# A change to a kernel

A Trainium2 kernel in raw Bass. Each change is traced through the code before it is run; then its result is given, and at the end why.

## The inputs

From the reference program:

~~~python
kernel_name = 'mk_gnn_preln_d4_gnn_r8_b7fc9b'
~~~

The reference program's inputs, by name, type and shape:

~~~text
x: float32 [384, 1024]
src: int32 [6144]
dst: int32 [6144]
edge_type_5: int32 [6144]
edge_weight: float32 [6144]
L0_gnn_edge_type_weights: float32 [4]
L0_gnn_wq: float32 [1024, 1024]
L0_gnn_bq: float32 [1024]
L0_gnn_wk: float32 [1024, 1024]
L0_gnn_bk: float32 [1024]
L0_gnn_wv: float32 [1024, 1024]
L0_gnn_bv: float32 [1024]
L0_gnn_wiq: float32 [1024, 1024]
L0_gnn_biq: float32 [1024]
L0_gnn_wik: float32 [1024, 1024]
L0_gnn_bik: float32 [1024]
L0_gnn_wiv: float32 [1024, 1024]
L0_gnn_biv: float32 [1024]
L0_gnn_wo: float32 [1024, 1024]
L0_gnn_bo: float32 [1024]
L1_gnn_W1: float32 [1024, 1500]
L1_gnn_b1: float32 [1500]
L1_gnn_W2: float32 [1500, 1024]
L1_gnn_b2: float32 [1024]
L2_gnn_W_self0: float32 [1024, 1024]
L2_gnn_W_neigh0: float32 [1024, 1024]
L2_gnn_b0: float32 [1024]
L2_gnn_W_self1: float32 [1024, 1024]
L2_gnn_W_neigh1: float32 [1024, 1024]
L2_gnn_b1: float32 [1024]
L3_gnn_bias: float32 [1024]
~~~

## The kernel

This version passes the check below. Parts that the changes do not touch are left out, as marked.

~~~python
from contextlib import ExitStack
import concourse.bass as bass
from concourse import mybir
ALU = mybir.AluOpType
ACT = mybir.ActivationFunctionType
F32 = mybir.dt.float32
F32R = mybir.dt.float32r
I32 = mybir.dt.int32
BF16 = mybir.dt.bfloat16
F16 = mybir.dt.float16
P = 128
BANK = 512
# ... lines 13 to 18 left out
def gnn_stack(nc, x, src, dst, etype, eweight, etw, wq, bq, wk, bk, wv, bv, wiq, biq, wik, bik, wiv, biv,
              wo, bo, w1, b1, w2, b2, wself0, wneigh0, sb0, wself1, wneigh1, sb1, b3, out):
    N, F = x.shape
    NT, KT = N // P, F // P
    E = src.shape[0]
    G = E // P
    MID = w1.shape[1]
    MT = -(-MID // P)
# ... lines 27 to 31 left out
    SLOTS = 4
    AHEAD = 3
    assert G * GROUP_BITS + LOWEST < 254 and E % P == 0 and N == NT * P and D == 64 and KT == 8
    with ExitStack() as ctx:
# ... lines 36 to 39 left out
        x_sb = sb("x_sb", [P, NT, F])
# ... lines 41 to 45 left out
        raw = sb("raw", [P, SLOTS, F])
        ring_hi, ring_lo = (sb(f"ring_{n}", [P, SLOTS, F], F32R) for n in ("hi", "lo"))
# ... lines 48 to 59 left out
        ident = sb("ident", [P, P])
        later = sb("later", [P, P])
        ones = sb("ones", [P, P], F32R)
        ROWS = dict(q=0, iq=8, k=16, ik=24, v=32, iv=40, mid=48, s0=48 + MT)
        NB = ROWS["s0"] + KT
        bias_rows = sb("bias_rows", [NB, P])
# ... lines 66 to 74 left out
        rstd = sb("rstd", [P, NT])
        nshift = sb("nshift", [P, NT])
# ... lines 77 to 82 left out
        ps = ctx.enter_context(nc.psum_tensor("ps", [P, 8, BANK], F32))
        tmp_n = tmp[:, :].rearrange("p (t f) -> p t f", t=NT)
# ... lines 85 to 91 left out
        k2 = [d_act[:, j * NT * F:(j + 1) * NT * F].rearrange("p (k n) -> p k n", n=N) for j in range(2)]
        m_t = [t[:, 0:MT * N].rearrange("p (k n) -> p k n", n=N) for t in (c_act, d_act)]
        stage_i = mask[0:G, :, :].rearrange("p t n -> p (t n)").bitcast(I32)
        stage = wedge[0:G, :, :].rearrange("p t n -> p (t n)")
        prob_tiles = [tmp[:, j * NT * N:(j + 1) * NT * N] for j in range(2)] + [
            hot[:, :, :, :].rearrange("p s j n -> p (s j n)")[:, 0:2 * NT * N].bitcast(F32)]
        FILL_TILES = [[b[:, j * N:(j + 1) * N] for b in bufs for j in range(n)] + [spare[:, 0:N], spare[:, N:2 * N]]
                      for bufs, n in (((d_act,), 2 * KT), ((a_hi, a_lo), KT))]
        mask_i = mask[:, :, :].bitcast(I32)
        keyeq = wedge[:, 2, 0:P]
# ... lines 102 to 107 stand in the diff
            return buf[0:LASTM if u == U_S0 - 1 else P, u % SLOTS, :]
        def prob(h, t, c=slice(0, N)):
            return prob_tiles[h % AHEAD][:, t * N + c.start:t * N + c.stop]
        def stat(buf, h, t=None):
            c = h % AHEAD * NT
            return buf[:, c:c + NT] if t is None else buf[:, c + t:c + t + 1]
        def wait_normed(eng, n, t):
            if t < NORM_ACT[n]:
                eng.wait_ge(normed_act, sum(NORM_ACT[:n]) + t + 1)
            else:
                eng.wait_ge(normed_dve, n * NT - sum(NORM_ACT[:n + 1]) + t + 1)
        def pair_out(i, t):
            return ps[:, 4 + (i * NT + t) % 4, 0:PAIR]
        def last_turn(t):
# ... lines 122 to 127 stand in the diff
        CONSTS = 10
        PARTS = [(t, slice(c, c + BANK)) for c in range(0, F, BANK) for t in range(NT)]
        PAIR = 2 * P
        PAIRS = KT // 2
        TURN_BANKS = ((6, 7, 5), (5, 3, 7))
        NORM_ACT = (2, 1, 2, NT)
        FILL = 6
        G2 = G - 2 * FILL
        assert G % SLOTS == 0 and G2 % SLOTS == 0
        GU = BANK // P
# ... lines 138 to 140 left out
        TURNED = [wq, wiq, wk, wik, wv, wiv, wo]
        U_W1 = len(TURNED) * KT
        U_W2 = U_W1 + MT
# ... lines 144 to 147 left out
        assert all(u % SLOTS == 0 for u in (U_W1, U_W2, U_S0, U_N1, U_S1, U_END))
        x_in = [sem(f"x_in{t}") for t in range(NT)]
        ids_in = sem("ids_in")
        bias_in = sem("bias_in")
# ... lines 152 to 154 left out
        landed = [sem(f"landed{s}") for s in range(SLOTS)]
        consts = sem("consts")
        turned_up = sem("turned_up")
        w_hi = sem("w_hi")
        w_lo = sem("w_lo")
        w_used = sem("w_used")
# ... lines 161 to 225 left out
        z_up = sem("z_up")
        z_hi = sem("z_hi")
        z_lo = sem("z_lo")
        s_up = sem("s_up")
        s_added = sem("s_added")
        h_up = sem("h_up")
        f_up = sem("f_up")
        block = ctx.enter_context(nc.Block())
        @block.sync
        def _(sp_):
# ... lines 236 to 256 stand in the diff
            def free_raw(u):
                if isinstance(u, int) and u >= U_W1 + SLOTS:
                    eng.wait_ge(w_hi, u - 3)
                    eng.wait_ge(w_lo, u - 3)
                else:
# ... lines 262 to 273 stand in the diff
                free_raw(u)
                eng.dma_start(raw[:, s, :].rearrange("p (k c) -> p k c", c=P)[:, :, 0:width],
                              w[:, o * P:o * P + width].rearrange("(k p) c -> p k c", p=P)).then_inc(landed[s], 16)
            def load_rows(w, k, u):
                s = u % SLOTS
                rows = min(P, w.shape[0] - k * P)
                free_raw(u)
                eng.dma_start(raw[0:rows, s, :], w[k * P:k * P + rows, :]).then_inc(landed[s], 16)
            for o in range(MT):
                load_cols(w1, o, U_W1 + o)
# ... lines 284 to 299 left out
            for t in range(NT):
                eng.wait_ge(xb_ready, 3 * NT + 2 * t + 2)
                eng.dma_start(out[t * P:(t + 1) * P, N:F], x_sb[:, t, N:F]).then_inc(out_done, 16)
            for t in range(NT):
                eng.wait_ge(x4_ready, t + 1)
                eng.dma_start(out[t * P:(t + 1) * P, 0:N], x_sb[:, t, 0:N]).then_inc(out_done, 16)
            eng.wait_ge(out_done, 2 * 16 * NT)
        @block.gpsimd
        def _(eng):
            eng.memset(bias_rows[:, :], 0.0).then_inc(consts, 1)
            eng.iota(iota_i[:, 0:P], pattern=[[1, P]], base=0, channel_multiplier=-1).then_inc(consts, 1)
            eng.wait_ge(consts, 2)
            eng.tensor_scalar(ident[:, :], iota_i[:, 0:P], 0.0, None, ALU.is_equal).then_inc(consts, 1)
# ... lines 313 to 327 left out
            def fill_rows(chunk):
                for j in range(FILL):
# ... lines 330 to 332 left out
                    eng.tensor_scalar(rows[1], iota[:, :], idx[:, 0, g:g + 1], as32(wt_hi[:, g:g + 1]),
# ... lines 334 to 336 left out
            def add_row(n):
                eng.wait_ge(brow_in, 16 * (n + 1))
                for t in range(NT):
                    wait_normed(eng, n, t)
                    eng.tensor_tensor(x_sb[:, t, :], x_sb[:, t, :], brow, ALU.add).then_inc(xb_ready, 1)
# ... lines 342 to 345 left out
            eng.tensor_tensor(sp[:, 1, :], sp[:, 3, :], sp[:, 1, :], ALU.subtract).then_inc(soft_step, 1)
# ... lines 347 to 377 left out
            for t in range(NT):
                d = adj[:, t, t * P:(t + 1) * P]
                eng.tensor_tensor(d, as32(d), ident[:, :], ALU.add).then_inc(adj_ready, 1)
# ... lines 381 to 383 left out
            eng.wait_ge(w_used, U_W2)
            fill_rows(1)
            eng.wait_ge(h_up, HALF * NT)
            for t in range(NT):
                d = adj[:, t, t * P:(t + 1) * P]
                eng.tensor_tensor(d, as32(d), ident[:, :], ALU.subtract).then_inc(adj_ready, 1)
            add_row(2)
            eng.wait_ge(brow_in, 16 * 4)
            for t in range(NT):
                wait_normed(eng, 3, t)
                for c in (slice(0, N), slice(N, F)):
                    eng.tensor_tensor(x_sb[:, t, c], x_sb[:, t, c], brow[:, c], ALU.add).then_inc(xb_ready, 1)
        @block.scalar
        def _(eng):
            def hi_of_unit(u, s, slot_free=True):
# ... lines 399 to 412 stand in the diff
                    eng.activation(rstd[:, t:t + 1], mv[:, t, 1:2], ACT.Sqrt).then_inc(std_up, 1)
                root(0)
                for t in range(NT):
                    if t + 1 < NT:
                        root(t + 1)
                    if t < NORM_ACT[n]:
                        eng.wait_ge(coef_up, n * NT + t + 1)
                        eng.activation(tmp_n[:, t, :], x_sb[:, t, :], ACT.Identity, scale=rstd[:, t:t + 1],
                                       bias=nshift[:, t:t + 1]).then_inc(normed_act, 1)
            def norms_hi(n, dst):
                for t, c in PARTS:
                    wait_normed(eng, n, t)
                    eng.activation(dst[0][:, t, c], tmp_n[:, t, c], ACT.Relu).then_inc(n_hi, 1)
            def turn_hi(n, tiles, dst):
                banks = TURN_BANKS[n // KT]
                for k in range(tiles):
                    eng.wait_ge(t_up, n + k + 1)
                    b = banks[k % 3]
                    eng.activation(dst[0][:, k:k + 1, :], ps[:, b:b + 1, 0:N], ACT.Relu).then_inc(t_hi, 1)
            norms(0)
            hi_of_unit(0, 0)
            turn_hi(0, KT, a_t)
            hi_of_unit(1, 1)
            eng.wait_ge(turned_small, 1)
            eng.activation(bias[:, :], ps[:, 7, 0:NB], ACT.Copy).then_inc(small_read, 1)
            eng.wait_ge(turned_small, 2)
            eng.activation(idx[:, :, :], ps[:, 6, 0:5 * G].rearrange("p (a g) -> p a g", a=5), ACT.Copy)\
               .then_inc(small_read, 1)
            eng.wait_ge(small_read, 1)
            def weigh(n, s):
                g1 = bass.ds(n, 1)
                if s % 2 == 0:
                    eng.activation(hot_wl[:, s, :], hot[:, s, 2, :], ACT.Copy, scale=wt_lo[:, g1])
                eng.activation(hot_wh[:, s, :], hot[:, s, 2, :], ACT.Copy, scale=as32(wt_hi[:, g1])).then_inc(weighed, 1)
            def edges_out():
# ... lines 448 to 450 left out
                with eng.Fori(1, G2 // SLOTS) as i:
# ... lines 452 to 456 left out
                eng.activation(wedge[:, 1, :], ps[:, WEIGHTS[1], 0:N], ACT.Copy).then_inc(wedge_ready, 1)
# ... lines 458 to 461 left out
            def softplus_steps():
                eng.wait_ge(soft_step, 1)
                eng.activation(sp[:, 1, :], sp[:, 1, :], ACT.Exp, scale=-1.0).then_inc(soft_step, 1)
                eng.wait_ge(soft_step, 2)
                eng.activation(sp[:, 2, :], sp[:, 1, :], ACT.Ln, bias=1.0).then_inc(soft_step, 1)
            def turned_out(L, u, o, s):
                eng.wait_ge(w_used, u + 1)
                src_ = ps[:, 4 + s % 2:5 + s % 2, 0:N]
                row = bass.ds(o + BIAS_COL[L], 1)
                eng.activation(LAYER_OUT[L][0][:, bass.ds(o, 1), :], src_, ACT.Identity,
                               bias=bias[:, row]).then_inc(acc_hi, 1)
            def v_out_hi(i, t):
                if t < NT - 1:
                    eng.wait_ge(v_up, i * (NT - 1) + t + 1)
                else:
                    eng.wait_ge(w_used, 5 * KT + 2 * i + 2)
                eng.activation(v_n[0][:, t, i * PAIR:(i + 1) * PAIR], pair_out(i, t), ACT.Copy).then_inc(v_hi, 1)
# ... lines 479 to 483 left out
            def probs_hi(h, par):
                for j in range(NT):
                    eng.wait_ge(pt_up, h * NT + j + 1)
                    eng.activation(b_t[0][:, par * NT + j, :], ps[:, 3 + j, 0:N], ACT.Copy).then_inc(pt_hi, 1)
            def heads_hi(h, pair, par):
                r = slice(D * par, D * par + D)
                eng.wait_ge(pv_up, h + 1)
                b = ROWS["iv"] + pair
                eng.activation(q2[0][r, bass.ds(pair, 1), :], ps[r, 6 + par:7 + par, 0:N],
                               ACT.Identity, bias=bias[r, b:b + 1]).then_inc(o_hi, 1)
            for L in range(len(TURNED)):
                if L == 6:
                    for h in range(H):
                        if h:
                            heads_hi(h - 1, (h - 1) // 2, (h - 1) % 2)
                        if h + 1 < H:
                            probs_hi(h + 1, (h + 1) % 2)
                        if h + AHEAD < H:
                            exps(h + AHEAD)
                    heads_hi(H - 1, (H - 1) // 2, (H - 1) % 2)
                if L == 2:
                    edges_out()
                    softplus_steps()
                if L == 4:
                    isd_roots()
                if L < 5:
                    with eng.Fori(0, KT // SLOTS) as i:
                        for s in range(SLOTS):
                            hi_of_unit(i * SLOTS + (L * KT + s + 2), (s + 2) % SLOTS)
                            turned_out(L, i * SLOTS + (L * KT + s), i * SLOTS + s, s)
                else:
                    for i in range(PAIRS):
                        for j in range(2):
                            hi_of_unit(L * KT + 2 * i + 2 + j, (2 * i + 2 + j) % SLOTS)
                        if L == 5:
                            for t in range(NT):
                                v_out_hi(i, t)
                                if i == PAIRS - 1:
                                    if t == NT - 1:
                                        probs_hi(0, 0)
                                    exps(t)
            def relu_tile(n, o, u, dst, rows=P):
                eng.wait_ge(w_used, u + 1)
                if n >= SLOTS:
                    eng.wait_ge(m_lo, n - SLOTS + 1)
                b = ROWS["mid"] + o if n < MT else ROWS["s0"] + o
# ... lines 530 to 532 left out
                eng.activation(dst[0][0:rows, o, :], t, ACT.Copy).then_inc(m_hi, 1)
            def aggregated_hi(n, dst):
                for k in range(KT):
                    eng.wait_ge(g_m, n + k + 1)
                    eng.activation(dst[0][:, k, :], tmp_t[:, k, :], ACT.Copy).then_inc(g_hi, 1)
# ... lines 538 to 540 left out
            for o in range(MT):
                relu_tile(o, o, U_W1 + o, m_t, P if o < MT - 1 else LASTM)
                hi_of_unit(U_W1 + o + 2, (o + 2) % SLOTS)
            for k in range(MT):
                hi_of_unit(U_W2 + k + 2, (k + 2) % SLOTS)
            def rows_hi(n, u_last, dst, scaled):
                for half in range(HALF):
                    for t in range(NT):
                        if half * NT + t < HALF * NT - 1:
                            eng.wait_ge(z_up, n + half * NT + t + 1)
                        else:
                            eng.wait_ge(w_used, u_last + 1)
                        d = dst[0][:, t, half * BANK:(half + 1) * BANK]
                        q = ps[:, 2 * t + half, :]
                        scale = col_isd[:, t:t + 1] if scaled else 1.0
                        eng.activation(d, q, ACT.Copy, scale=scale).then_inc(z_hi, 1)
# ... lines 557 to 561 left out
            for o in range(KT):
                hi_of_unit(U_S0 + 2 * o + 2, (2 * o + 2) % SLOTS)
                relu_tile(MT + o, o, U_S0 + 2 * o + 1, k2)
                hi_of_unit(U_S0 + 2 * o + 3, (2 * o + 3) % SLOTS)
            eng.wait_ge(wedge_added, 2 * NT)
            for k in range(NT):
                eng.activation(b_t[0][:, k, :], wedge[:, k, :], ACT.Copy).then_inc(wedge_hi, 1)
            for k in range(KT):
                hi_of_unit(U_N1 + k + 2, (k + 2) % SLOTS)
            rows_hi(HALF * NT - 1, U_S1 - 1, c_n, False)
            for k in range(KT - 2):
                hi_of_unit(U_S1 + k + 2, (k + 2) % SLOTS)
            for t in range(NT):
                n = 3 * NT + t
                eng.wait_ge(var_up, n + 1)
                eng.activation(rstd[:, t:t + 1], mv[:, t, 1:2], ACT.Sqrt).then_inc(std_up, 1)
                eng.wait_ge(coef_up, n + 1)
                eng.activation(tmp_n[:, t, 0:N], x_sb[:, t, 0:N], ACT.Identity, scale=rstd[:, t:t + 1],
                               bias=nshift[:, t:t + 1]).then_inc(normed_act, 1)
                eng.wait_ge(t_up, 2 * KT + t + 1)
                eng.activation(a_t[0][:, 0:NT, t * P:(t + 1) * P], last_turn(t), ACT.Relu).then_inc(t_hi, 1)
        @block.vector
        def _(eng):
            steps = [0]
            def link(ins):
# ... lines 587 to 601 stand in the diff
                eng.wait_ge(stats_up, seen)
                link(eng.bn_aggr(mv[:, t, :], stats[:, t, 0:parts, :].rearrange("p a b -> p (a b)")))
                eng.tensor_scalar(mv[:, t, 1:2], mv[:, t, 1:2], EPS, None, ALU.add).then_inc(var_up, 1)
            def coefs(n, t, by=None):
                eng.wait_ge(std_up, n * NT + t + 1)
                r = rstd[:, t:t + 1]
                link(eng.reciprocal(r, r))
                if by is not None:
                    link(eng.tensor_tensor(r, r, by[:, t:t + 1], ALU.mult))
                eng.tensor_scalar(nshift[:, t:t + 1], mv[:, t, 0:1], r, -1.0, ALU.mult, ALU.mult).then_inc(coef_up, 1)
            def norm_tile(n, t, by=None):
                coefs(n, t, by)
                eng.wait_ge(coef_up, n * NT + t + 1)
                eng.tensor_scalar(tmp_n[:, t, :], x_sb[:, t, :], rstd[:, t:t + 1], nshift[:, t:t + 1],
                                  ALU.mult, ALU.add).then_inc(normed_dve, 1)
            def norms_lo(n, dst):
                for j, (t, c) in enumerate(PARTS):
                    eng.wait_ge(n_hi, (n - 1) * len(PARTS) + j + 1)
                    eng.scalar_tensor_tensor(dst[1][:, t, c], tmp_n[:, t, c], 0.0, as32(dst[0][:, t, c]), ALU.max,
                                             ALU.subtract).then_inc(n_lo, 1)
            def turn_lo(n, tiles, dst):
                banks = TURN_BANKS[n // KT]
                for k in range(tiles):
                    eng.wait_ge(t_hi, n + k + 1)
                    eng.scalar_tensor_tensor(dst[1][:, k, :], ps[:, banks[k % 3], 0:N], 0.0, as32(dst[0][:, k, :]),
                                             ALU.max, ALU.subtract).then_inc(t_lo, 1)
            for t in range(NT):
                eng.wait_ge(x_in[t], 16)
                for half in range(HALF):
                    part_stats(t, half)
                variance(t, (t + 1) * HALF)
                if t == 1:
# ... lines 634 to 642 stand in the diff
                                     ALU.mult, ALU.add).then_inc(ids_flat, 1)
            def find_dups(u):
                for g in range(GU * u, GU * (u + 1)):
                    if g:
                        eng.wait_ge(keys_read, g)
                    else:
                        eng.wait_ge(small_read, 2)
                        eng.wait_ge(consts, CONSTS)
                    if g % GU == 0:
                        eng.wait_ge(keys_up, u + 1)
# ... lines 653 to 656 left out
            def powers():
# ... lines 658 to 667 left out
                link(eng.tensor_tensor(wt_lo[:, :], idx[:, 3, :], as32(wt_hi[:, :]), ALU.subtract))
            def hot_rows1(g, s):
                g1 = bass.ds(g, 1)
# ... lines 671 to 675 left out
            def hot_rows2(g, s):
                g1 = bass.ds(g, 1)
# ... lines 678 to 682 left out
            def edges_out():
                with eng.Fori(1, G // SLOTS) as i:
# ... lines 685 to 692 left out
                for g in range(SLOTS - 1, 3 * SLOTS):
# ... lines 694 to 697 left out
                    elif t < 2 * NT:
# ... lines 699 to 704 left out
                with eng.Fori(3, G2 // SLOTS) as i:
# ... lines 706 to 724 left out
            def turned_out(L, u, o, s):
                eng.wait_ge(acc_hi, u + 1)
                hi, lo = (LAYER_OUT[L][j][:, bass.ds(o, 1), :] for j in range(2))
                src_ = ps[:, 4 + s % 2:5 + s % 2, 0:N]
                eng.scalar_tensor_tensor(lo, src_, bias[:, bass.ds(o + BIAS_COL[L], 1)], as32(hi), ALU.add,
                                         ALU.subtract).then_inc(acc_free, 1)
# ... lines 731 to 740 left out
            def probs_lo(h, par):
                for j in range(NT):
                    eng.wait_ge(pt_hi, h * NT + j + 1)
                    eng.tensor_tensor(b_t[1][:, par * NT + j, :], ps[:, 3 + j, 0:N],
                                      as32(b_t[0][:, par * NT + j, :]), ALU.subtract).then_inc(pt_lo, 1)
            def heads_lo(h, pair, par):
                r = slice(D * par, D * par + D)
                eng.wait_ge(o_hi, h + 1)
                b = ROWS["iv"] + pair
                eng.scalar_tensor_tensor(q2[1][r, bass.ds(pair, 1), :], ps[r, 6 + par:7 + par, 0:N],
                                         bias[r, b:b + 1], as32(q2[0][r, bass.ds(pair, 1), :]), ALU.add,
                                         ALU.subtract).then_inc(o_lo, 1)
            for L in range(len(TURNED)):
                if L == 2:
                    edges_out()
                if L == 3:
                    degrees()
                if L == 6:
                    row_sums(1)
                    probs_lo(0, 0)
                    for h in range(H):
                        if h + 2 < H:
                            row_sums(h + 2)
                        if h + AHEAD < H:
                            mask_scores(h + AHEAD)
                        if h:
                            heads_lo(h - 1, (h - 1) // 2, (h - 1) % 2)
                        if h + 1 < H:
                            probs_lo(h + 1, (h + 1) % 2)
                    heads_lo(H - 1, (H - 1) // 2, (H - 1) % 2)
# ... lines 771 to 776 stand in the diff
                            find_dups(u)
                        elif u == U_DUPS:
                            powers()
                        elif u == U_DUPS + 1:
                            for s in range(SLOTS):
                                hot_rows1(s, s)
# ... lines 783 to 794 stand in the diff
                                eng.wait_ge(v_hi, i * NT + t + 1)
                                eng.tensor_tensor(v_n[1][:, t, c], pair_out(i, t), as32(v_n[0][:, t, c]),
                                                  ALU.subtract).then_inc(v_lo, 1)
                                if i == PAIRS - 1:
                                    if t == 0:
                                        eng.wait_ge(mask_ready, NT)
                                    mask_scores(t)
                                    if t == 1:
                                        row_sums(0)
                            else:
                                if t < NT - 1:
                                    eng.wait_ge(y_up, i * (NT - 1) + t + 1)
                                else:
                                    eng.wait_ge(w_used, L * KT + 2 * i + 2)
                                if i == 0 and t == 0:
                                    eng.wait_ge(xb_ready, NT)
                                eng.tensor_tensor(x_sb[:, t, c], pair_out(i, t), x_sb[:, t, c],
# ... lines 812 to 825 left out
            def aggregated_lo(n, row, dst):
                eng.wait_ge(n_lo, (n // KT + 1) * len(PARTS))
                for k in range(KT + 1):
                    if k < KT:
                        eng.wait_ge(g_up, n + k + 1)
                        eng.tensor_tensor(tmp_t[:, k, :], ps[:, 6 + k % 2, 0:N], row[:, :], ALU.mult).then_inc(g_m, 1)
                    if k:
                        eng.wait_ge(g_hi, n + k)
                        eng.tensor_tensor(dst[1][:, k - 1, :], tmp_t[:, k - 1, :], as32(dst[0][:, k - 1, :]),
                                          ALU.subtract).then_inc(g_lo, 1)
            def relu_lo(n, o, dst, rows=P):
                eng.wait_ge(m_hi, n + 1)
                eng.tensor_tensor(dst[1][0:rows, o, :], tmp_t[0:rows, n % SLOTS, :], as32(dst[0][0:rows, o, :]),
                                  ALU.subtract).then_inc(m_lo, 1)
# ... lines 840 to 842 left out
            for o in range(MT):
                relu_lo(o, o, m_t, P if o < MT - 1 else LASTM)
                lo_of_unit(U_W1 + o + 2, (o + 2) % SLOTS)
            for k in range(MT):
                lo_of_unit(U_W2 + k + 2, (k + 2) % SLOTS)
            def rows_lo(n, dst, scaled):
                for half in range(HALF):
                    for t in range(NT):
# ... lines 851 to 854 left out
                        if scaled:
                            last = eng.scalar_tensor_tensor(lo, q, col_isd[:, t:t + 1], as32(hi), ALU.mult,
                                                            ALU.subtract)
                        else:
                            last = eng.tensor_tensor(lo, q, as32(hi), ALU.subtract)
                        last.then_inc(z_lo, 1)
            def add_aggregated(b, blocks, half, t, col, ready):
                eng.wait_ge(h_up, blocks + b + 1)
                xs = x_sb[:, t, half * BANK:(half + 1) * BANK]
# ... lines 864 to 883 left out
            for o in range(KT):
                lo_of_unit(U_S0 + 2 * o + 2, (2 * o + 2) % SLOTS)
                relu_lo(MT + o, o, k2)
                lo_of_unit(U_S0 + 2 * o + 3, (2 * o + 3) % SLOTS)
            eng.wait_ge(wedge_hi, NT)
            for k in range(NT):
                eng.tensor_tensor(b_t[1][:, k, :], wedge[:, k, :], as32(b_t[0][:, k, :]),
                                  ALU.subtract).then_inc(wedge_lo, 1)
            for k in range(KT):
                lo_of_unit(U_N1 + k + 2, (k + 2) % SLOTS)
            rows_lo(HALF * NT, c_n, False)
            for k in range(KT - 2):
                lo_of_unit(U_S1 + k + 2, (k + 2) % SLOTS)
            eng.wait_ge(xb_ready, 3 * NT)
            for half in range(HALF):
                for t in range(NT):
                    if half * NT + t < HALF * NT - 1:
                        eng.wait_ge(s_up, half * NT + t + 1)
                    else:
                        eng.wait_ge(w_used, U_END)
                    xs = x_sb[:, t, half * BANK:(half + 1) * BANK]
                    eng.tensor_tensor(xs, ps[:, 2 * t + half, :], xs, ALU.add).then_inc(s_added, 1)
            eng.wait_ge(s_added, HALF * NT)
            def last_lo(t):
                eng.wait_ge(t_hi, 2 * KT + t + 1)
                cols = slice(t * P, (t + 1) * P)
                eng.scalar_tensor_tensor(a_t[1][:, 0:NT, cols], last_turn(t), 0.0, as32(a_t[0][:, 0:NT, cols]),
                                         ALU.max, ALU.subtract).then_inc(t_lo, 1)
            def last_add(t):
                eng.wait_ge(xb_ready, 3 * NT + 2 * t + 1)
                eng.wait_ge(f_up, t + 1)
                eng.tensor_tensor(x_sb[:, t, 0:N], ps[:, t, 0:N], x_sb[:, t, 0:N], ALU.add).then_inc(x4_ready, 1)
# ... lines 916 to 922 left out
                        coefs(3, t - 1)
                variance(t, NT * (2 * HALF + PAIRS) + b + 1)
            coefs(3, NT - 1)
            last_lo(1)
            last_lo(2)
            for t in range(NT):
                last_add(t)
        @block.tensor
        def _(eng):
            def mm3(out_, l, r, first, last):
# ... lines 933 to 947 stand in the diff
                    if k >= 3:
                        eng.wait_ge(t_lo, n + k - 2)
# ... lines 950 to 957 stand in the diff
                eng.wait_ge(bias_in, 16 * 9)
                eng.transpose(ps[:, 7, 0:NB], bias_rows[:, :], ident[0:NB, 0:NB]).then_inc(turned_small, 1)
                eng.wait_ge(ids_flat, 1)
                for j in range(5):
                    tr = eng.transpose(ps[:, 6, j * G:(j + 1) * G], stage[:, j * P:(j + 1) * P], ident[0:G, 0:G])
                tr.then_inc(turned_small, 1)
                eng.wait_ge(small_read, 2)
            def keys(u):
                if u == 0:
                    small()
                if u >= 2:
                    eng.wait_ge(keys_read, GU * (u - 1))
                for j in range(GU):
                    g = GU * u + j
                    tr = eng.transpose(ps[:, 6 + u % 2, j * P:(j + 1) * P],
                                       idx[:, 4, g:g + 1].to_broadcast([P, P]), ident[:, :])
                tr.then_inc(keys_up, 1)
# ... lines 975 to 990 left out
            def edges_in():
                eng.wait_ge(w_lo, 2 * KT + 2)
                for base, groups, edge_pass in ((0, G, edge_pass1), (G, G2, edge_pass2)):
# ... lines 994 to 997 left out
                    with eng.Fori(1, groups // SLOTS - 1) as i:
# ... lines 999 to 1001 left out
                        edge_pass(base + groups - SLOTS + s, s, False, s == SLOTS - 1)
                eng.wait_ge(adj_raw, NT)
                eng.wait_ge(bits_read, NT)
                for s in range(NT):
                    eng.matmul(ps[:, 7, 0:N], ones[:, :], adj[:, s, :], start=s == 0, stop=s == NT - 1)
                for t in range(NT):
                    for s in range(NT):
                        mm = eng.matmul(ps[:, 7, N + 2 * t:N + 2 * t + 2], adj[:, s, t * P:(t + 1) * P], ones[:, 0:2],
                                        start=s == 0, stop=s == NT - 1)
                mm.then_inc(deg_up, 1)
# ... lines 1012 to 1025 stand in the diff
                    if x_split:
                        eng.wait_ge(t_lo, k + 1)
                    mm = mm3(ps[:, 4 + s % 2, 0:N], ring(s, k), [b[:, k, :] for b in LAYER_IN[L]], k == 0, k == KT - 1)
                mm.then_inc(w_used, 1)
            def scores(h):
                r = slice(D * (h % 2), D * (h % 2) + D)
                for t in range(NT):
                    if h >= 1:
                        eng.wait_ge(sc_read, (h - 1) * NT + t + 1)
                    mm3(ps[:, t, 0:N], [q[r, h // 2, t * P:(t + 1) * P] for q in q2], [k[r, h // 2, :] for k in k2],
                        True, True).then_inc(sc_up, 1)
            def turn_probs(h):
                for j in range(NT):
                    if h >= 1:
                        eng.wait_ge(pt_lo, (h - 1) * NT + j + 1)
                    for t in range(NT):
                        if j == 0:
                            eng.wait_ge(p_ready, h * NT + t + 1)
                        tr = eng.transpose(ps[:, 3 + j, t * P:(t + 1) * P], prob(h, t, slice(j * P, (j + 1) * P)),
                                           ident[:, :])
                    tr.then_inc(pt_up, 1)
            def attend(h, par):
                if h >= 2:
                    eng.wait_ge(o_lo, h - 1)
                for j in range(NT):
                    eng.wait_ge(pt_lo, h * NT + j + 1)
                    mm = mm3(ps[:, 6 + par, 0:N], [v[:, j, (h // 2) * P:(h // 2 + 1) * P] for v in v_n],
                             [q[:, par * NT + j, :] for q in b_t], j == 0, j == NT - 1)
                mm.then_inc(pv_up, 1)
# ... lines 1055 to 1063 stand in the diff
                    else:
                        eng.wait_ge(o_lo, H)
                s = u % SLOTS
                for t in range(NT):
                    if i * NT + t >= 4:
                        eng.wait_ge(v_lo if L == 5 else x1_ready, i * NT + t - 3)
                    for k in range(KT):
                        mm = mm3(pair_out(i, t), [b[:, k, t * P:(t + 1) * P] for b in LAYER_IN[L]],
                                 [b[:, s:s + 2, k * P:(k + 1) * P] for b in (ring_hi, ring_lo)], k == 0, k == KT - 1)
                    if t < NT - 1:
                        mm.then_inc(v_up if L == 5 else y_up, 1)
                    else:
                        mm.then_inc(w_used, 2)
                    if L == 5 and i == PAIRS - 1:
                        if t == 0:
                            eng.wait_ge(w_lo, u + 4)
                        scores(t)
            for L in range(len(TURNED)):
                if L == 2:
                    edges_in()
# ... lines 1084 to 1097 stand in the diff
                if L == 5:
                    eng.wait_ge(v_lo, PAIRS * NT)
                    turn_probs(0)
                    for h in range(H):
                        if h + AHEAD < H:
                            scores(h + AHEAD)
                        if h + 1 < H:
                            turn_probs(h + 1)
                        attend(h, h % 2)
            def aggregate(n, act, parts):
# ... lines 1108 to 1117 left out
            def relu_unit(n, u, act, first, last, m=P, counts=None):
                s = u % SLOTS
                eng.wait_ge(w_lo, u + 1)
                if first and n >= 2:
                    eng.wait_ge(m_r, n - 1)
                for k in range(KT):
                    if counts is not None:
# ... lines 1125 to 1127 left out
                mm.then_inc(w_used, 1)
            def rows_layer(act, u0, tiles, lastrows, ready, up, bank_free):
                for k in range(tiles):
                    u = u0 + k
                    r = P if k < tiles - 1 else lastrows
                    eng.wait_ge(w_lo, u + 1)
                    eng.wait_ge(m_lo, ready + k + 1)
                    for half in range(HALF):
                        for t in range(NT):
                            if k == 0:
                                bank_free(half * NT + t)
                            mm = mm3(ps[:, 2 * t + half, :], [a[0:r, k, t * P:(t + 1) * P] for a in act],
                                     [b[0:r, u % SLOTS, half * BANK:(half + 1) * BANK] for b in (ring_hi, ring_lo)],
                                     k == 0, k == tiles - 1)
                            if half * NT + t == HALF * NT - 1:
                                mm.then_inc(w_used, 1)
                            elif k == tiles - 1:
# ... lines 1145 to 1165 left out
            for o in range(MT):
                relu_unit(o, U_W1 + o, a_t, True, True, P if o < MT - 1 else LASTM,
# ... lines 1168 to 1191 left out
            def turn_last(t):
                wait_normed(eng, 3, t)
                for k in range(NT):
                    tr = eng.transpose(ps[:, NT + t, k * P:(k + 1) * P], tmp_n[:, t, k * P:(k + 1) * P], ident[:, :])
                tr.then_inc(t_up, 1)
# ... lines 1197 to 1227 left out
~~~

## The check

Each version is built for the chip and then run in the instruction-level simulator with its race detector on. The run must end, and the outputs must be finite and agree with the reference within bounds. A version can fail by a data race, a semaphore race, a deadlock, NaN or inf, wrong values, a read of memory that it has not written, or a refusal by the build. The simulator fills memory that was never written with NaN and refuses most reads of bytes that still belong to an earlier tile. The race detector takes semaphore waits and drains, with what follows from them, as order. Queue order serves between TensorE's matmuls and transposes, except in the row-tile case below; on another engine it does not order a compute instruction's write after an earlier compute instruction's read, whatever the distance. It also counts as data races, when nothing orders them, two engines on one PSUM bank and 32-partition quadrant, reads included; two matmuls from different row tiles of one tiling mode into one bank and quadrant; and two Pool instructions in which different Q7 cores both read or both write the same 16 partitions, the cores being counted from each operand's start partition. A wait on an engine's compute instruction covers its earlier compute instructions. Most reads of SBUF or PSUM bytes last written under another tensor's name are refused, padding included.

## Change 1, to the kernel above

~~~diff
--- before.py
+++ after.py
@@ -102,6 +102,13 @@
         code = [wedge[:, 2, P + j * G:P + (j + 1) * G] for j in range(2)]
         hot_dst, hot_wh, hot_wl = k2[0][:, 0:SLOTS, :], k2[0][:, SLOTS:2 * SLOTS, :], k2[1][:, 0:SLOTS, :]
         brow = mask[:, :, :].rearrange("p t n -> p (t n)")[:, 0:F]
+        QUADS = 4
+        QW = P // QUADS
+        spread = [True] * 6 + [False]
+        def flipped(s):
+            return ps[:, 2 * (s % 2):2 * (s % 2) + 2, :].rearrange("p h c -> p (h c)")
+        def fan(v):
+            return v.rearrange("(a k r) -> k a r", a=QUADS, r=QW)
         def unit_part(u, buf):
             if u == U_W2 - 1:
                 return buf[:, u % SLOTS, :].rearrange("p (k c) -> p k c", c=P)[:, :, 0:LASTM]
@@ -122,6 +129,8 @@
             return ps[:, NT + t, 0:N].rearrange("p (k n) -> p k n", n=P)
         def as32(ap):
             return ap.bitcast(F32)
+        def landings(u):
+            return 16 * (QUADS * U_W1 // SLOTS + (u - U_W1) // SLOTS + 1)
         LAYER_IN = [a_t, b_t, a_t, b_t, a_t, b_t, q2]
         LAYER_OUT = [b_t, q2, b_t, k2, b_t]
         BIAS_COL = [ROWS[r] for r in ("q", "iq", "k", "ik", "v")]
@@ -236,21 +245,38 @@
             eng = sp_
             for t in range(NT):
                 eng.dma_start(x_sb[:, t, :], x[t * P:(t + 1) * P, :]).then_inc(x_in[t], 16)
+            def load_turned(L, o, s):
+                w = TURNED[L]
+                out_rows = w.rearrange("(b o c) i -> o c b i", b=QUADS, c=QW) if L in (0, 2, 4) \
+                    else w.rearrange("(o b c) i -> o c b i", b=QUADS, c=QW)
+                combed = w.rearrange("(o c b) (k a r) -> o a c (b k) r", c=QW, b=QUADS, a=QUADS, r=QW)
+                for a in range(QUADS):
+                    part_ = slice(a * QW, (a + 1) * QW)
+                    if spread[L]:
+                        eng.dma_start(raw[part_, s, :].rearrange("p (b i) -> p b i", b=QUADS),
+                                      out_rows[o, :, :, a * 2 * P:(a + 1) * 2 * P]).then_inc(landed[s], 16)
+                    else:
+                        eng.dma_start(raw[part_, s, :].rearrange("p (j r) -> p j r", r=QW),
+                                      combed[o, a]).then_inc(landed[s], 16)
             for s in range(2):
-                eng.dma_start(raw[:, s, :], TURNED[0][s * P:(s + 1) * P, :]).then_inc(landed[s], 16)
+                load_turned(0, s, s)
             for j, v in enumerate((src, dst, etype)):
                 eng.dma_start(stage_i[:, j * P:(j + 1) * P], v.rearrange("(g p) -> g p", p=P)).then_inc(ids_in, 16)
             eng.dma_start(stage[:, 3 * P:4 * P], eweight.rearrange("(g p) -> g p", p=P)).then_inc(ids_in, 16)
             eng.wait_ge(consts, 1)
             for name, v in (("q", bq), ("iq", biq), ("k", bk), ("ik", bik), ("v", bv), ("iv", biv), ("s0", sb0)):
-                eng.dma_start(bias_rows[ROWS[name]:ROWS[name] + KT, :], v.rearrange("(k p) -> k p", p=P)).then_inc(bias_in, 16)
+                row = bias_rows[ROWS[name]:ROWS[name] + KT, :]
+                if name in ("q", "k", "v"):
+                    eng.dma_start(row.rearrange("k (a r) -> k a r", a=QUADS), fan(v)).then_inc(bias_in, 16)
+                else:
+                    eng.dma_start(row, v.rearrange("(k p) -> k p", p=P)).then_inc(bias_in, 16)
             full = (MT - 1) * P
             eng.dma_start(bias_rows[ROWS["mid"]:ROWS["mid"] + MT - 1, :],
                           b1[0:full].rearrange("(k p) -> k p", p=P)).then_inc(bias_in, 16)
             r = ROWS["mid"] + MT - 1
             eng.dma_start(bias_rows[r:r + 1, 0:LASTM], b1[full:MID].rearrange("(a n) -> a n", a=1)).then_inc(bias_in, 16)
             for s in range(2, SLOTS):
-                eng.dma_start(raw[:, s, :], TURNED[0][s * P:(s + 1) * P, :]).then_inc(landed[s], 16)
+                load_turned(0, s, s)
             eng.dma_start(sp[:, 0, :], etw.partition_broadcast(P)).then_inc(etw_in, 16)
             eng.wait_ge(ids_flat, 1)
             eng.dma_start(brow, bo.partition_broadcast(P)).then_inc(brow_in, 16)
@@ -262,12 +288,11 @@
                     eng.wait_ge(turned_up, u - 3)
             for s in range(SLOTS):
                 free_raw(SLOTS + s)
-                eng.dma_start(raw[:, s, :], TURNED[0][(SLOTS + s) * P:(SLOTS + s + 1) * P, :]).then_inc(landed[s], 16)
+                load_turned(0, SLOTS + s, s)
             for L in range(1, len(TURNED)):
-                with eng.Fori(0, KT // SLOTS) as i:
-                    for s in range(SLOTS):
-                        eng.wait_ge(turned_up, i * SLOTS + (L * KT + s - 3))
-                        eng.dma_start(raw[:, s, :], TURNED[L][bass.ds(i * (SLOTS * P) + s * P, P), :]).then_inc(landed[s], 16)
+                for o in range(KT):
+                    free_raw(L * KT + o)
+                    load_turned(L, o, o % SLOTS)
             def load_cols(w, o, u):
                 s = u % SLOTS
                 width = min(P, w.shape[1] - o * P)
@@ -399,14 +424,14 @@
                 if isinstance(u, int) and u >= U_W1:
                     if slot_free:
                         eng.wait_ge(w_used, u - 3)
-                    eng.wait_ge(landed[s], 16 * (u // SLOTS + 1))
+                    eng.wait_ge(landed[s], landings(u))
                     d, r = unit_part(u, ring_hi), unit_part(u, raw)
                     eng.activation(d, r, ACT.Copy).then_inc(w_hi, 1)
                 else:
+                    if not isinstance(u, int) or u >= SLOTS:
+                        eng.wait_ge(w_used, u - 3)
                     eng.wait_ge(turned_up, u + 1)
-                    tp = 2 * (s % 2)
-                    eng.activation(ring_hi[:, s, :], ps[:, tp:tp + 2, :].rearrange("p b c -> p (b c)"),
-                                   ACT.Copy).then_inc(w_hi, 1)
+                    eng.activation(ring_hi[:, s, :], flipped(s), ACT.Copy).then_inc(w_hi, 1)
             def norms(n):
                 def root(t):
                     eng.wait_ge(var_up, n * NT + t + 1)
@@ -587,15 +612,19 @@
                 steps[0] += 1
                 ins.then_inc(dve_step, 1)
                 eng.wait_ge(dve_step, steps[0])
+            def flip(u, s, plain=True):
+                eng.wait_ge(landed[s], u // SLOTS * (16 * QUADS) + 16 * QUADS if isinstance(u, int) else u)
+                to = flipped(s).rearrange("p (k b c) -> p k b c", b=QUADS, c=QW) if plain else                     flipped(s).rearrange("p (k c b) -> p k b c", b=QUADS, c=QW)
+                eng.transpose(to,
+                              raw[:, s, :].rearrange("p (b k r) -> p k b r", b=QUADS, r=QW)).then_inc(turned_up, 1)
             def lo_of_unit(u, s):
                 eng.wait_ge(w_hi, u + 1)
                 if isinstance(u, int) and u >= U_W1:
                     d, r, h = (unit_part(u, b) for b in (ring_lo, raw, ring_hi))
                     eng.tensor_tensor(d, r, as32(h), ALU.subtract).then_inc(w_lo, 1)
                 else:
-                    tp = 2 * (s % 2)
-                    eng.tensor_tensor(ring_lo[:, s, :], ps[:, tp:tp + 2, :].rearrange("p b c -> p (b c)"),
-                                      as32(ring_hi[:, s, :]), ALU.subtract).then_inc(w_lo, 1)
+                    eng.tensor_tensor(ring_lo[:, s, :], flipped(s), as32(ring_hi[:, s, :]),
+                                      ALU.subtract).then_inc(w_lo, 1)
             def part_stats(t, part, width=BANK):
                 eng.bn_stats(stats[:, t, part, :], x_sb[:, t, part * width:(part + 1) * width]).then_inc(stats_up, 1)
             def variance(t, seen, parts=HALF):
@@ -634,9 +663,12 @@
                     coefs(0, 0)
             coefs(0, 1)
             norm_tile(0, 2)
+            flip(0, 0)
             lo_of_unit(0, 0)
+            flip(1, 1)
             turn_lo(0, KT, a_t)
             lo_of_unit(1, 1)
+            flip(2, 2)
             eng.wait_ge(ids_in, 16 * 4)
             link(eng.tensor_copy(stage[:, 0:3 * P], stage_i[:, 0:3 * P]))
             eng.scalar_tensor_tensor(stage[:, 4 * P:5 * P], stage[:, 0:P], float(N), stage[:, P:2 * P],
@@ -771,6 +803,7 @@
                 if L < 2:
                     for o in range(KT):
                         u = L * KT + o
+                        flip(u + 3, (u + 3) % SLOTS)
                         lo_of_unit(u + 2, (u + 2) % SLOTS)
                         turned_out(L, u, o, o % SLOTS)
                         if u < U_DUPS:
@@ -783,12 +816,17 @@
                 elif L < 5:
                     with eng.Fori(0, KT // SLOTS) as i:
                         for s in range(SLOTS):
+                            v = L * KT + s + 3
+                            flip(i * (16 * QUADS) + 16 * QUADS * (v // SLOTS + 1), v % SLOTS)
                             lo_of_unit(i * SLOTS + (L * KT + s + 2), (s + 2) % SLOTS)
                             turned_out(L, i * SLOTS + (L * KT + s), i * SLOTS + s, s)
                 else:
                     for i in range(PAIRS):
                         for j in range(2):
-                            lo_of_unit(L * KT + 2 * i + 2 + j, (2 * i + 2 + j) % SLOTS)
+                            v = L * KT + 2 * i + 2 + j
+                            if v + 1 < U_W1:
+                                flip(v + 1, (v + 1) % SLOTS, v + 1 < 6 * KT)
+                            lo_of_unit(v, v % SLOTS)
                         for t in range(NT):
                             c = slice(i * PAIR, (i + 1) * PAIR)
                             if L == 5:
@@ -933,15 +971,7 @@
                 eng.matmul(out_, l[0], r[0], start=first, stop=False)
                 eng.matmul(out_, l[1], r[0], start=False, stop=False)
                 return eng.matmul(out_, l[0], r[1], start=False, stop=last)
-            def turn_unit(landed_value, s):
-                eng.wait_ge(landed[s], landed_value)
-                for k in range(KT):
-                    tr = eng.transpose(ps[:, 2 * (s % 2) + k // 4, (k % 4) * P:(k % 4 + 1) * P],
-                                       raw[:, s, k * P:(k + 1) * P], ident[:, :])
-                tr.then_inc(turned_up, 1)
             eng.wait_ge(consts, 3)
-            turn_unit(16, 0)
-            turn_unit(16, 1)
             def turn(n, tiles, norm):
                 banks = TURN_BANKS[n // KT]
                 for k in range(tiles):
@@ -950,8 +980,9 @@
                     for t in range(NT):
                         if k == 0:
                             wait_normed(eng, norm, t)
-                        tr = eng.transpose(ps[:, banks[k % 3], t * P:(t + 1) * P], tmp_n[:, t, k * P:(k + 1) * P],
-                                           ident[:, :])
+                        cols = tmp_n[:, t, :].rearrange("p (a k r) -> p k a r", a=QUADS, r=QW)[:, k] if norm == 0 \
+                            else tmp_n[:, t, k * P:(k + 1) * P]
+                        tr = eng.transpose(ps[:, banks[k % 3], t * P:(t + 1) * P], cols, ident[:, :])
                     tr.then_inc(t_up, 1)
             turn(0, KT, 0)
             def small():
@@ -1012,14 +1043,12 @@
                 eng.wait_ge(wedge_ready, NT)
             def ring(s, k, m=P):
                 return [b[:, s, k * P:k * P + m] for b in (ring_hi, ring_lo)]
-            def turned_unit(L, u, s, landed_value, bank_free=True, x_split=False):
+            def turned_unit(L, u, s, bank_free=True, x_split=False):
                 eng.wait_ge(w_lo, u + 1)
                 if bank_free:
                     eng.wait_ge(acc_free, u - 1)
                 if L in (1, 3, 5):
                     eng.wait_ge(acc_free, L * KT - 1)
-                if landed_value is not None:
-                    turn_unit(landed_value, (s + 2) % SLOTS)
                 for k in range(KT):
                     if k == KT - 1 and L in (1, 3, 5):
                         eng.wait_ge(acc_free, L * KT)
@@ -1055,9 +1084,6 @@
             def pair(L, i):
                 u = L * KT + 2 * i
                 eng.wait_ge(w_lo, u + 2)
-                for v in (u + 2, u + 3):
-                    if v < U_W1:
-                        turn_unit(16 * (v // SLOTS + 1), v % SLOTS)
                 if i == 0:
                     if L == 5:
                         eng.wait_ge(acc_free, L * KT)
@@ -1084,14 +1110,13 @@
                 if L < 2:
                     for o in range(KT):
                         u = L * KT + o
-                        turned_unit(L, u, u % SLOTS, 16 * ((u + 2) // SLOTS + 1), u >= 2, u == 0)
+                        turned_unit(L, u, u % SLOTS, u >= 2, u == 0)
                         if u < U_DUPS:
                             keys(u)
                 elif L < 5:
                     with eng.Fori(0, KT // SLOTS) as i:
                         for s in range(SLOTS):
-                            v = L * KT + s + 2
-                            turned_unit(L, i * SLOTS + (L * KT + s), s, i * 16 + 16 * (v // SLOTS + 1))
+                            turned_unit(L, i * SLOTS + (L * KT + s), s)
                 else:
                     for i in range(PAIRS):
                         pair(L, i)
~~~

### Trace

**Step 1. The hunks in order.**
- Names: QUADS=4, QW=32, `spread`, `flipped(s)` (banks 0,1 for even s, 2,3 for odd), `fan`, and `landings(u)`.
- SP: `load_turned` makes four DMAs of 32 partitions per unit, so `landed[s]` rises by 64. The q, k and v bias rows are fanned. The weight loops are unrolled.
- ACT: `hi_of_unit` gains `w_used >= u-3` and reads `flipped(s)`.
- DVE: the new `flip` transposes `raw` into `flipped(s)` and increments `turned_up`. It is placed in the prologue, at u+3 for L<5, and at v+1 for L=5,6.
- PE: `turn_unit` is removed with its `landed` waits. `turn` takes strided columns for norm 0.

**Step 2. Do the landing counts agree?** There are 56 turned units, 14 per slot, giving 14*64 = 896. `landings(56)` = 16*(56+0+1) = 912, which is 896+16. In the Fori at L=2, s=0: v=19, slot 3, i=0 waits 64*(4+1)=320. Unit 19 is the fifth in slot 3, so 320 is right, and i=1 waits 384 for unit 23. The next load into a slot waits `turned_up >= u-3`, so unit u-4 has been flipped after its full count. Neither a partial count nor a foreign increment can meet these waits.

**Step 3. Is every unit flipped once?** The prologue flips 0,1,2. L<2 gives 3..18, L=2..4 gives 19..42, L=5 gives 43..50, and L=6 gives 51..55 through `if v + 1 < U_W1`. That is 56 increments, in order. The waits of the first four W1 loads, 53..56, are therefore met.

**Step 4. Is the layout right?** `raw[a*32+c, b*256+k*32+r]` holds w[row(b,c), a*256+k*32+r]. Block transposes of 32x32 give partition a*32+r, column k*128+b*32+c. Norm 0's `(a k r) -> p k a r` puts feature a*256+k*32+r on the same partition. For L=0,2,4 output row b*256+o*32+c lands on partition b*32+c, the order in which L=1,3,5 consume it. `fan(v)` arranges the bias likewise. For L=6 the row is o*128+c*4+b and `(k c b)` puts it in column c*4+b, against natural k tiles from `q2`. The layout is consistent.

**Step 5. Operands.** The Vector transpose reads fp32 SBUF and writes fp32 PSUM. The Trainium skill's Vector page describes 32x32 blocks and lists SBUF as that path's destination, while its PSUM page allows 4-byte Vector writes. Whether the builder accepts the three free dimensions is not shown. The printed lines prove no refusal.

**Step 6. Does the ring stay safe without the PE chain?** ACT writes `ring_hi[:, s]` after `w_used >= u-3`, meaning unit u-4 has been consumed. At L=5, i=0, j=1, u=43 needs 40, which earlier layers supply. DVE writes `ring_lo` after `w_hi >= u+1`, which inherits that. No cycle appears here.

**Step 7. What now frees the flipped banks?** Flip(u+2) overwrites the banks of unit u, which ACT reads in `hi_of_unit(u)` and DVE reads in `lo_of_unit(u)`. ACT's read is covered because `lo_of_unit(u)` waits `w_hi >= u+1` ahead of the flip on the same queue. DVE's own read needs `w_lo >= u+1` or a wait on a later DVE instruction. The removed `turn_unit` stood behind `wait_ge(w_lo, u + 1)` on PE. `flip` waits only on `landed[s]`.

**Step 8. Does something incidental cover it?**
- Prologue: flip(2) against lo(0). `turn_lo` at k=3 waits `t_hi >= 4`, which needs `t_up >= 4`, which needs `t_lo >= 1`, a DVE instruction after lo(0). This one is ordered.
- Flip(3) against lo(1): the `link(eng.tensor_copy(...))` covers it.
- L=2, s=1 of the Fori: flip(20) writes banks 0,1, last read by lo(18) at s=0. Between them stands only `turned_out` for unit 16. It waits `acc_hi >= 17`, from ACT after `w_used >= 17`, from PE after `w_lo >= 17`, which does not cover lo(18). The landing wait for unit 20 descends from `turned_up >= 17`, which is flip(16). Lo(18) is on neither chain.
- L=5, i=0: j=0 issues flip(43), lo(42); j=1 issues flip(44), lo(43). Lo(42) reads banks 0,1 and the next instruction, flip(44), writes banks 0,1. Its wait is `landed[0]`, which descends from `turned_up >= 41`. Again nothing waits on `w_lo >= 43`.

On the Vector engine, queue order does not order a write after an earlier read in the stated check. This is an unordered PSUM access pair, and it recurs on every schedule.

**Step 9. Do other users of banks 0..3 meet data flipped earlier than before?** The lead is now three units. At L=5, i=3, j=1, v=49, so flip(50) fills banks 0,1 before lo(49). PE then waits `w_lo >= u+4` = 50 and issues `scores(0)` into `ps[:, t, 0:N]`, t=0..2. Banks 0,1 still hold unit 50, since ACT runs `hi_of_unit(50)` only at L=6, i=0, after all heads. ACT would read score values as wo weights in columns 0:N of each bank. The old `pair(5, 3)` turned nothing beyond unit 49 before the scores. This would be a finite wrong result.

**Step 10. The same at the edge pass.** Flip(18) is issued at u=15 into banks 0,1, ahead of `edges_in`, which waits `w_lo >= 18`. The accumulation banks are in left-out lines, so this place is not decided.

**Step 11. Weighing.** Two faults stand on printed lines. The missing order between `lo_of_unit` and the second following `flip` first appears at the latest in the L=2 loop. The overwrite of unit 50 comes much later and would show only in the compared outputs. The race detector should therefore speak first: a data race on the flipped PSUM banks is forecast. Wrong values are the next most likely outcome, then a build refusal of the new transpose operands.

Verdict before the run: it fails with a data race (chance of passing: 4 in 100).

### Result

The version was refused by the build.

~~~text
AssertionError: matmul: the stationary operand (lhsT) lowers to [[3072, 128], [256, 4], [1, 32]], which must be a [K, M] pattern with exactly one free dimension (got 3 dims including the partition dim); slice or rearrange lhsT so its free dims merge (the compiler back end: "RHS AP can only have one free dimension")
  line 1250, in kernel: gnn_stack(nc, *args)
  line 968, in gnn_stack: @block.tensor
  line 987, in _: turn(0, KT, 0)
  line 985, in turn: tr = eng.transpose(ps[:, banks[k % 3], t * P:(t + 1) * P], cols, ident[:, :])
~~~

## Trying a fix

The message refuses the stationary operand `[[3072, 128], [256, 4], [1, 32]]`. In `turn`, norm 0 picks `[:, k]` from `(a k r)`: four runs of 32 columns, 256 apart, which cannot merge into one free dimension. The new `cols` expression set this off. A repair can make these 128 columns adjacent. Dealing the features into `(k a r)` order when norm 0 writes `tmp_n`, on both writing engines, keeps one transpose per tile. The patch also mends the hidden faults of steps 7 to 10: `flip` waits for `w_lo` at `u - 1`, unit 18 is flipped after the edge banks are read, and unit 50 after the heads. In ACT's L=0 Fori, unit 2 makes `w_used >= u - 3` a wait for -1, so that layer is unrolled.

~~~diff
--- before.py
+++ after.py
@@ -108,4 +108,9 @@
         def flipped(s):
             return ps[:, 2 * (s % 2):2 * (s % 2) + 2, :].rearrange("p h c -> p (h c)")
+        def normed(n, t):
+            if n:
+                return tmp_n[:, t, :], x_sb[:, t, :]
+            return (tmp_n[:, t, :].rearrange("p (k a r) -> p a k r", a=QUADS, r=QW),
+                    x_sb[:, t, :].rearrange("p (a k r) -> p a k r", a=QUADS, r=QW))
         def fan(v):
             return v.rearrange("(a k r) -> k a r", a=QUADS, r=QW)
@@ -443,5 +448,5 @@
                     if t < NORM_ACT[n]:
                         eng.wait_ge(coef_up, n * NT + t + 1)
-                        eng.activation(tmp_n[:, t, :], x_sb[:, t, :], ACT.Identity, scale=rstd[:, t:t + 1],
+                        eng.activation(*normed(n, t), ACT.Identity, scale=rstd[:, t:t + 1],
                                        bias=nshift[:, t:t + 1]).then_inc(normed_act, 1)
             def norms_hi(n, dst):
@@ -532,5 +537,9 @@
                 if L == 4:
                     isd_roots()
-                if L < 5:
+                if L < 1:
+                    for o in range(KT):
+                        hi_of_unit(o + 2, (o + 2) % SLOTS)
+                        turned_out(L, o, o, o % SLOTS)
+                elif L < 5:
                     with eng.Fori(0, KT // SLOTS) as i:
                         for s in range(SLOTS):
@@ -613,6 +622,8 @@
                 ins.then_inc(dve_step, 1)
                 eng.wait_ge(dve_step, steps[0])
-            def flip(u, s, plain=True):
-                eng.wait_ge(landed[s], u // SLOTS * (16 * QUADS) + 16 * QUADS if isinstance(u, int) else u)
+            def flip(u, s, plain=True, full=None):
+                if not isinstance(u, int) or u >= 2:
+                    eng.wait_ge(w_lo, u - 1)
+                eng.wait_ge(landed[s], 16 * QUADS * (u // SLOTS + 1) if full is None else full)
                 to = flipped(s).rearrange("p (k b c) -> p k b c", b=QUADS, c=QW) if plain else                     flipped(s).rearrange("p (k c b) -> p k b c", b=QUADS, c=QW)
                 eng.transpose(to,
@@ -642,5 +653,5 @@
                 coefs(n, t, by)
                 eng.wait_ge(coef_up, n * NT + t + 1)
-                eng.tensor_scalar(tmp_n[:, t, :], x_sb[:, t, :], rstd[:, t:t + 1], nshift[:, t:t + 1],
+                eng.tensor_scalar(*normed(n, t), rstd[:, t:t + 1], nshift[:, t:t + 1],
                                   ALU.mult, ALU.add).then_inc(normed_dve, 1)
             def norms_lo(n, dst):
@@ -786,4 +797,8 @@
                 if L == 2:
                     edges_out()
+                    eng.wait_ge(adj_raw, NT)
+                    eng.wait_ge(bits_read, NT)
+                    eng.wait_ge(wedge_ready, NT)
+                    flip(2 * KT + 2, 2)
                 if L == 3:
                     degrees()
@@ -801,8 +816,10 @@
                             probs_lo(h + 1, (h + 1) % 2)
                     heads_lo(H - 1, (H - 1) // 2, (H - 1) % 2)
+                    flip(6 * KT + 2, 2, False)
                 if L < 2:
                     for o in range(KT):
                         u = L * KT + o
-                        flip(u + 3, (u + 3) % SLOTS)
+                        if u < 2 * KT - 1:
+                            flip(u + 3, (u + 3) % SLOTS)
                         lo_of_unit(u + 2, (u + 2) % SLOTS)
                         turned_out(L, u, o, o % SLOTS)
@@ -818,5 +835,6 @@
                         for s in range(SLOTS):
                             v = L * KT + s + 3
-                            flip(i * (16 * QUADS) + 16 * QUADS * (v // SLOTS + 1), v % SLOTS)
+                            flip(i * SLOTS + v, v % SLOTS,
+                                 full=i * (16 * QUADS) + 16 * QUADS * (v // SLOTS + 1))
                             lo_of_unit(i * SLOTS + (L * KT + s + 2), (s + 2) % SLOTS)
                             turned_out(L, i * SLOTS + (L * KT + s), i * SLOTS + s, s)
@@ -825,5 +843,5 @@
                         for j in range(2):
                             v = L * KT + 2 * i + 2 + j
-                            if v + 1 < U_W1:
+                            if v + 1 < U_W1 and v != 6 * KT + 1:
                                 flip(v + 1, (v + 1) % SLOTS, v + 1 < 6 * KT)
                             lo_of_unit(v, v % SLOTS)
@@ -981,7 +999,6 @@
                         if k == 0:
                             wait_normed(eng, norm, t)
-                        cols = tmp_n[:, t, :].rearrange("p (a k r) -> p k a r", a=QUADS, r=QW)[:, k] if norm == 0 \
-                            else tmp_n[:, t, k * P:(k + 1) * P]
-                        tr = eng.transpose(ps[:, banks[k % 3], t * P:(t + 1) * P], cols, ident[:, :])
+                        tr = eng.transpose(ps[:, banks[k % 3], t * P:(t + 1) * P], tmp_n[:, t, k * P:(k + 1) * P],
+                                           ident[:, :])
                     tr.then_inc(t_up, 1)
             turn(0, KT, 0)
~~~

Each transpose of norm 0 again reads 128 adjacent columns, holding the same features as before. Every unit is still flipped once and in order, and each flip waits on a subtraction issued earlier on its own queue, so no cycle appears. What remains open is whether the builder takes the three free dimensions of the Vector transpose, its PSUM destination and the split DMA views, and what the left-out edge lines do with `wedge_ready` and the banks. Chance of passing: 50 in 100.

The patched version passed the check.

The run confirms that the patched version builds and passes; it was not run on a chip. The patch cures the refusal. It deals the features as the text above it says. For norm 0 `normed` gives `tmp_n` the view `p (k a r) -> p a k r` and `x_sb` the view `p (a k r) -> p a k r`, so feature a*256+k*32+r goes to column k*128+a*32+r. The transpose of tile k then puts feature a*256+k*32+r on partition a*32+r, as change 1 read there. `load_turned` and `flip` still put weight feature a*256+k*32+r there for L=0, 2 and 4, so by the printed lines these layers pair inputs with the right weights. The pass shows that the outputs stayed within the bounds. The patch gives up the early flips of units 18 and 50 and ACT's loop at L=0. "each flip waits on a subtraction" is false for units 0 and 1, which have no `w_lo` wait. Calling step 10 a fault guessed at left-out lines. No run tested its hunk, the `flip` wait or the unrolling alone.

## Why change 1 failed

The message states the deciding rule: the stationary operand must have exactly one free dimension. It also shows that `eng.transpose` passes its input as `lhsT`; the Trainium skill's TensorE page describes a PE transpose as a matmul with the data as one operand. Before the change, `tmp_n[:, t, k * P:(k + 1) * P]` was one contiguous run of 128 elements, so the rule was met. The assertion is raised while the kernel is being built.

On a chip. The build refuses this version, so no program exists and nothing reaches a chip.

The trace in hindsight. Step 4 read the strided columns only for the feature order and closed with "The layout is consistent". Step 5 checked the operands of the new Vector transpose and never those of the changed PE transpose, although step 1 had noted that "`turn` takes strided columns for norm 0". Forming the steps of `[:, k]` against the old single run would have shown a second free dim. The builder's limit itself is known here from the message.

The build stopped before either forecast fault could show, so no run shows them alone. The patched version has neither. `flip` now waits `w_lo` at `u - 1`, which covers the read in `lo_of_unit(u - 2)` that step 8 found unordered. Unit 50 is flipped after the last `heads_lo`, which removes the overwrite of step 9.

Step 6 missed that the new `w_used >= u - 3` becomes a wait for -1 in ACT's L=0 loop. What the check makes of such a wait is not shown.

To carry over. When a change gives a TensorE transpose or matmul a rearranged stationary operand, write out its [step, count] pairs and check that the free dims merge into one, apart from checking that the order of the values is right.
